# A change to a kernel

A Trainium2 kernel in raw Bass. Each change is traced through the code before it is run; then its result is given, and at the end why.

## The inputs

From the reference program:

~~~python
kernel_name = 'mk_adj_resnorm_d4_adj_r2_6f4469'
~~~

The reference program's inputs, by name, type and shape:

~~~text
x: float32 [8, 1024, 128]
adj: int32 [8, 1024, 1024]
L0_gnn_W: float32 [256, 128]
L0_gnn_b: float32 [128]
L1_gnn_W: float32 [128, 128]
L1_gnn_b: float32 [128]
L1_gnn_a: float32 [256]
L2_gnn_W: float32 [128, 128]
L2_gnn_a: float32 [256, 1]
L3_gnn_att_W: float32 [128, 128]
L3_gnn_W0: float32 [128, 128]
L3_gnn_b0: float32 [128]
L3_gnn_W1: float32 [128, 128]
L3_gnn_b1: float32 [128]
~~~

## The kernel

This version passes the check below. Parts that the changes do not touch are left out, as marked.

~~~python
import concourse.bass as bass
from concourse import mybir
from contextlib import ExitStack
F32 = mybir.dt.float32
BF16 = mybir.dt.bfloat16
I32 = mybir.dt.int32
U32 = mybir.dt.uint32
U8 = mybir.dt.uint8
ALU = mybir.AluOpType
ACT = mybir.ActivationFunctionType
AX = mybir.AxisListType
P = 128
# ... lines 13 to 15 left out
GROUP = 4
TOP = 32
# ... lines 18 to 20 left out
class Signal:
    def __init__(self, ctx, nc, name, per, unit=1, ahead=0):
        self.sem = ctx.enter_context(nc.semaphore(name))
        self.per, self.unit, self.ahead = per, unit, ahead
    def at(self, b, k):
        return b * (self.per * self.unit) + (k + self.ahead) * self.unit
    def raised_by(self, instruction):
        return instruction.then_inc(self.sem, self.unit)
class Steps:
    def __init__(self, eng):
        self.settle = eng.drain
    def done(self, instruction):
# ... lines 33 to 45 stand in the diff
    B, N, C = x.shape
    T = N // P
    PAIRS = T // 2
    G = N // GROUP
    GP = P // GROUP
    LOOPED = B - 2
# ... lines 52 to 56 left out
    with ExitStack() as ctx:
# ... lines 58 to 61 left out
        def signal(name, per, unit=1, ahead=0):
            return Signal(ctx, nc, name, per, unit, ahead)
        ident = sb("ident", [P, P])
        ident_bf = sb("ident_bf", [P, P], BF16)
        ones = sb("ones", [P, P])
        pack_w = sb("pack_w", [P, GP], BF16)
        group_key = sb("group_key", [P, G])
        w0_sb = sb("w0_sb", [P, 2, P])
        b0_row = sb("b0_row", [1, P])
# ... lines 71 to 82 left out
        adj_bf = sb("adj_bf", [P, 2, N], BF16)
        adj_u8 = [sb(f"adj_u8{i}", [P, T, N], U8) for i in range(2)]
        adj_t = [sb(f"adj_t{i}", [P, T, N], BF16) for i in range(2)]
# ... lines 86 to 89 left out
        keys = sb("keys", [P, 2, G])
# ... lines 91 to 94 left out
        members = sb("members", [P, 2, GROUP, TOP])
# ... lines 96 to 99 left out
        rows = sb("rows", [P, T, SAMPLES], U32)
        gathered = sb("gathered", [P, RING, SAMPLES * C])
        pooled = sb("pooled", [P, T, C])
        xs = [sb(f"xs{i}", [P, T, C]) for i in range(2)]
        xt = sb("xt", [P, N])
# ... lines 105 to 110 left out
        pooled_t = probs_t[:, 0, :]
# ... lines 112 to 115 left out
        head = xt[:, :].rearrange("p (t c) -> p t c", t=T)
# ... lines 117 to 139 left out
        turn = ps("turn", [P, T, P], BF16)
# ... lines 141 to 143 left out
        low, high = big[:, 0:N], big[:, N:2 * N]
        low_t = low.rearrange("p (t c) -> p t c", t=T)
        high_t = high.rearrange("p (t c) -> p t c", t=T)
        heads = big[:, :].rearrange("p (t c) -> p t c", t=T)
        side_t = side[:, :].rearrange("p (t c) -> p t c", t=T)
        halves = [slice(0, 512), slice(512, 1024)]
# ... lines 150 to 156 left out
        out_stored = signal("out_stored", 1, 16, ahead=1)
        adj_converted = signal("adj_converted", T)
        adj_narrowed = signal("adj_narrowed", T)
        adj_turned = signal("adj_turned", T)
        adj_t_ready = signal("adj_t_ready", T)
        packed_ready = signal("packed_ready", PAIRS)
        packed_read = signal("packed_read", PAIRS)
        rows_ready = signal("rows_ready", PAIRS)
# ... lines 165 to 175 stand in the diff
        x_normed = signal("x_normed", 4, ahead=1)
        x_normed2 = signal("x_normed2", 4)
        cols_psum = signal("cols_psum", 2)
# ... lines 179 to 206 left out
        att_tanh = signal("att_tanh", 2 * T, ahead=1)
# ... lines 208 to 211 left out
        loads = [(w0_sb[:, :, :], w0.rearrange("(h p) o -> p h o", p=P)),
                 (b0_row[:, :], b0.rearrange("(a c) -> a c", a=1)),
# ... lines 214 to 223 left out
        def _(sp):
            def load_adj(b, t):
                if not (isinstance(b, int) and b == 0 and t < 2):
                    sp.wait_ge(adj_narrowed.sem, adj_narrowed.at(b, t - 1))
                adj_loaded[t % 2].raised_by(sp.dma_start(adj_in[:, t % 2, :], adj_tiles[b, t]))
            def load_x(b, slot):
                if not (isinstance(b, int) and b < 2):
                    sp.wait_ge(out_stored.sem, out_stored.at(b - 1, 0))
                sp.dma_start(xs[slot][:, :, :], x_tiles[b]).then_inc(x_loaded[slot].sem, 16)
# ... lines 233 to 242 stand in the diff
            sp.sem_inc(out_stored.sem, out_stored.unit)
            for t in range(2):
                load_adj(0, t)
            for dst, src in loads:
                with nc.allow_non_contiguous_dma(reason="small weights"):
# ... lines 248 to 256 stand in the diff
            for b in range(LOOPED, B):
                graph(b, b % 2, False)
            sp.wait_ge(out_stored.sem, out_stored.at(B, 0))
        @block.gpsimd
        def _(pool):
            nc.gpsimd.memset(ident[:, :], 0.0).then_inc(consts, 1)
            nc.gpsimd.memset(pack_w[:, :], 0.0).then_inc(consts, 1)
            nc.gpsimd.memset(ones[:, :], 1.0).then_inc(consts, 1)
# ... lines 265 to 267 left out
            nc.gpsimd.affine_select(out=ident[:, :], in_=ident[:, :], compare_op=ALU.not_equal, fill=1.0,
# ... lines 269 to 276 left out
            def gather(b, t):
                if t % 2 == 0:
                    pool.wait_ge(rows_ready.sem, rows_ready.at(b, t // 2 + 1))
                if not (isinstance(b, int) and b == 0 and t < RING):
                    pool.wait_ge(rows_pooled.sem, rows_pooled.at(b, t - RING + 1))
                pool.sem_inc(gathers_begun, 1)
                for k in range(SAMPLES):
                    rows_gathered[t % RING].raised_by(pool.indirect_dma_start(
                        out=gathered[:, t % RING, k * C:(k + 1) * C], out_offset=None, in_=x_rows,
                        in_offset=bass.IndirectOffsetOnAxis(ap=rows[:, t, k:k + 1], axis=0),
                        bounds_check=B * N - 1, oob_is_err=False))
            for t in range(T):
                gather(0, t)
            with pool.Fori(1, B) as b:
                for t in range(T):
# ... lines 292 to 298 stand in the diff
                    act.wait_ge(adj_loaded[t % 2].sem, adj_loaded[t % 2].at(b, t // 2 + 1))
                    adj_converted.raised_by(nc.scalar.activation(
# ... lines 301 to 309 stand in the diff
                act.wait_ge(x_turned.sem, x_turned.at(b, layer + 1))
                xt_ready.raised_by(nc.scalar.activation(xt[:, :], low, ACT.Copy, accum_out=x_sum[:, 0:1]))
            def norm_half(b, slot, layer):
                act.wait_ge(norm_scale.sem, norm_scale.at(b, layer + 1))
                for t in range(T // 2, T):
                    if layer == 3 and t == T - 1:
                        act.wait_ge(x_normed.sem, x_normed.at(b, 4))
# ... lines 317 to 323 stand in the diff
                sum_ready.raised_by(nc.scalar.copy(value_sum[:, 0:C], side[0:1, 512:512 + C]))
                act.wait_ge(shifts_ready.sem, shifts_ready.at(b, layer))
                act.wait_ge(row_psum.sem, row_psum.at(b, layer))
                nc.scalar.activation(col_gain[:, :], col_gap[:, :], ACT.Exp, scale=NEG_SLOPE - 1.0,
                                     bias=col_shift[:, 0:1])
                row_gain_ready.raised_by(nc.scalar.activation(row_gain[:, :], low, ACT.Exp, scale=1.0 - NEG_SLOPE,
                                                              bias=row_shift[:, 0:1]))
                value_gain_ready.raised_by(nc.scalar.activation(
                    values[:, :, C:C + 1].rearrange("p t a -> p (t a)"), col_gap[:, :], ACT.Exp))
                act.wait_ge(value_gain_ready.sem, value_gain_ready.at(b, layer))
                act.wait_ge(z_psum.sem, z_psum.at(b, layer))
                for t in range(T):
# ... lines 336 to 342 stand in the diff
                    nc.scalar.activation(relu_part[:, t, :], heads[:, t, 0:C], ACT.Relu, scale=recip[:, t:t + 1])
                    last = nc.scalar.activation(exp_part[:, t, :], heads[:, t, 0:C], ACT.Exp,
# ... lines 345 to 367 stand in the diff
                act.wait_ge(xw_psum.sem, xw_psum.at(b, 1))
                xw_ready.raised_by(nc.scalar.copy(values[:, :, 0:C], low_t))
                for t in range(T + 2):
                    if t < T:
                        act.wait_ge(row_max.sem, row_max.at(b, t + 1))
                        if t >= 3:
                            act.wait_ge(att_turned.sem, att_turned.at(b, t - 2))
                        att_exp.raised_by(nc.scalar.activation(work[:, t % 3, :], (low, high)[t % 2], ACT.Exp,
                                                               bias=neg_max[:, t:t + 1]))
# ... lines 377 to 387 stand in the diff
                                                                scale=recip[:, t:t + 1]))
                    if step == 0:
                        act.wait_ge(y_turned.sem, y_turned.at(b, 1))
# ... lines 391 to 399 stand in the diff
            act.wait_ge(setup_psum, 1)
            for l in range(2):
                nc.scalar.copy(gat_wt[l][:, :], side[:, l * P:(l + 1) * P])
            nc.scalar.copy(score_bias[:, 0:1], side[:, 256:257])
            nc.scalar.mul(neg_score_bias[:, 0:1], side[:, 256:257], -1.0)
            nc.scalar.mul(score_bias[:, 1:2], side[:, 256:257], 0.0)
            nc.scalar.mul(neg_score_bias[:, 1:2], side[:, 256:257], 0.0).then_inc(setup_done, 1)
            act.wait_ge(setup_psum, 2)
            for l in range(2):
# ... lines 409 to 417 stand in the diff
            for b in range(LOOPED, B):
                graph(b, b % 2, False)
        @block.tensor
        def _(pe):
            def transposes(dst, src):
# ... lines 423 to 437 stand in the diff
                    pe.wait_ge(adj_t_ready.sem, adj_t_ready.at(b, t + 1))
                    for j in range(T):
                        last = nc.tensor.matmul(packed[:, t % 2, j * GP:(j + 1) * GP],
# ... lines 441 to 446 stand in the diff
                                            stop=bias_row is None)
                    if bias_row is not None:
                        last = nc.tensor.matmul(dst[:, t, :], ones[0:1, :], bias_row, start=False, stop=True)
                return last
            def turn_x(b, slot, layer):
                x_turned.raised_by(transposes(low, xs[slot]))
                pe.wait_ge(xt_ready.sem, xt_ready.at(b, layer + 1))
# ... lines 454 to 460 stand in the diff
                for t in range(T):
                    last = nc.tensor.matmul(side[:, 2 * t:2 * t + 2], xt[:, t * P:(t + 1) * P],
                                            gat_srow[l][:, :, 0], start=True, stop=True)
                cols_psum.raised_by(last)
                w = gat_wt[0] if l == 0 else gat_w[1]
                last = nc.tensor.matmul(side[0:1, 512:512 + C], x_sum[:, 0:1], w[:, :], start=True, stop=(l == 1))
                if l == 0:
                    last = nc.tensor.matmul(side[0:1, 512:512 + C], n_nodes[:, :], b1_row[:, :], start=False,
                                            stop=True)
                sum_psum.raised_by(last)
                for half in halves:
                    last = nc.tensor.matmul(low[:, half], gat_srow[l][:, 0, :], xt[:, half], start=True, stop=True)
                row_psum.raised_by(last)
                pe.wait_ge(lanes_ready.sem, lanes_ready.at(b, layer))
                pe.wait_ge(sum_ready.sem, sum_ready.at(b, layer))
                lanes_turned.raised_by(nc.tensor.transpose(side[0:2, 512:512 + P], lane_top[:, :], ident[:, :]))
                project(high_t, w[:, :], b1_row[:, :] if l == 0 else None, range(T // 2))
                pe.wait_ge(tops_ready.sem, tops_ready.at(b, layer))
                tops_spread.raised_by(nc.tensor.matmul(side[:, 1020:1022], ones[0:2, :], both_diag[:, :],
                                                       start=True, stop=True))
                z_psum.raised_by(project(high_t, w[:, :], b1_row[:, :] if l == 0 else None, range(T // 2, T)))
                pe.wait_ge(row_gain_ready.sem, row_gain_ready.at(b, layer))
                pe.wait_ge(z_ready.sem, z_ready.at(b, layer))
                for t in range(T):
                    nc.tensor.matmul(heads[:, t, 0:C + 1], iso_row[:, t * P:(t + 1) * P], value_sum[:, :],
                                     start=(t % 2 == 0), stop=False, skip_group_check=True)
                for j in range(T):
                    pe.wait_ge(gat_probs.sem, gat_probs.at(b, l * T + j + 1))
                    for t in range(T):
                        last = nc.tensor.matmul(heads[:, t, 0:C + 1], probs_t[:, j, t * P:(t + 1) * P],
                                                values[:, j, :], start=False, stop=(j == T - 1),
# ... lines 492 to 503 stand in the diff
                x_turned.raised_by(transposes(low, xs[slot]))
                pe.wait_ge(rows_ready.sem, rows_ready.at(b, PAIRS))
                for t in range(T):
# ... lines 507 to 528 stand in the diff
                    last = nc.tensor.matmul(high[:, half], watt_sb[:, :], xt[:, half], start=True, stop=True)
                q_psum.raised_by(last)
                xw_psum.raised_by(project(low_t, w3_sb[0][:, :], b3_row[0][:, :]))
                pe.wait_ge(q_ready.sem, q_ready.at(b, 1))
                pe.wait_ge(xw_ready.sem, xw_ready.at(b, 1))
                for t in range(T + 2):
                    if t < T:
                        if t >= 2:
                            pe.wait_ge(att_exp.sem, att_exp.at(b, t - 1))
                        for half in halves:
                            last = nc.tensor.matmul((low, high)[t % 2][:, half], queries[:, t * P:(t + 1) * P],
                                                    xt[:, half], start=True, stop=True)
                        logits_psum.raised_by(last)
                    if t >= 2:
                        pe.wait_ge(att_masked.sem, att_masked.at(b, t - 1))
                        if t >= 3:
                            pe.wait_ge(att_t_ready.sem, att_t_ready.at(b, t - 2))
                        for m in range(T):
# ... lines 547 to 556 stand in the diff
                        if t % 4 == 3:
                            att_heads.raised_by(last)
                    if step == 0:
                        pe.wait_ge(att_tanh.sem, att_tanh.at(b, T))
                        y_turned.raised_by(transposes(high, head))
# ... lines 562 to 569 stand in the diff
            for l in range(2):
                nc.tensor.transpose(side[:, l * P:(l + 1) * P], gat_w[l][:, :], ident[:, :])
# ... lines 572 to 576 left out
            for l in range(2):
                w = gat_w[0] if l == 0 else gat_wt[1]
                for h in range(2):
                    last = nc.tensor.matmul(high[:, (2 * l + h) * P:(2 * l + h + 1) * P], w[:, :],
# ... lines 581 to 589 stand in the diff
            for b in range(LOOPED, B):
                graph(b, b % 2, False)
        @block.vector
        def _(dve):
            steps = Steps(dve)
            done, settle, link = steps.done, steps.settle, steps.link
            def bc(ap, shape):
                return ap.to_broadcast(shape)
            def top_32(dst, src):
                for k in range(0, TOP, 8):
# ... lines 600 to 602 left out
                                                         in_values=src[i], imm_value=0.0))
                        settle()
# ... lines 605 to 611 stand in the diff
                nc.vector.tensor_scalar(connected[slot][:, two], degree[slot][:, two], 0.0, None, ALU.is_gt)
                nc.vector.tensor_scalar(pool_floor[slot][:, two], degree[slot][:, two], float(SAMPLES), LOWEST,
                                        ALU.is_gt, ALU.mult)
                for i in range(2):
                    done(nc.vector.scalar_tensor_tensor(out=keys[:, i, :], in0=packed[:, i, :], scalar=0.0,
                                                        in1=group_key[:, :], op0=ALU.is_gt, op1=ALU.mult))
                settle()
# ... lines 619 to 624 stand in the diff
                for bit in range(GROUP):
                    done(nc.vector.tensor_scalar(top_bit[:, bit, :, :], top_int[:, :, :], bit, 1,
                                                 ALU.logical_shift_right, ALU.bitwise_and))
                settle()
                for bit in range(GROUP):
                    done(nc.vector.scalar_tensor_tensor(out=members[:, :, bit, :], in0=top_base[:, :, :],
                                                        scalar=float(bit), in1=top_bit[:, bit, :, :],
                                                        op0=ALU.subtract, op1=ALU.mult))
                settle()
                top_32(top_members, [members[:, i, :, :].rearrange("p g k -> p (g k)") for i in range(2)])
                first = top_members[:, :, 0:SAMPLES]
                link(nc.vector.scalar_tensor_tensor(out=missing[:, :, :], in0=first, scalar=0.0,
                                                    in1=bc(top_members[:, :, 0:1], [P, 2, SAMPLES]),
                                                    op0=ALU.is_equal, op1=ALU.mult))
                link(nc.vector.tensor_tensor(row_f[:, :, :], missing[:, :, :], first, ALU.add))
                link(nc.vector.tensor_scalar(row_f[:, :, :], row_f[:, :, :], -1.0, float(N), ALU.mult, ALU.add))
                rows_ready.raised_by(nc.vector.tensor_scalar(rows[:, two, :], row_f[:, :, :], float(N - 1),
                                                             row_base[:, 0:1], ALU.min, ALU.add))
                if pair == PAIRS - 1:
                    dve.wait_ge(rows_ready.sem, rows_ready.at(b, PAIRS))
                    link(nc.vector.tensor_scalar(row_base[:, :], row_base[:, :], float(N), None, ALU.add))
            def pool_tile(b, slot, t):
                ring = rows_gathered[t % RING]
                dve.wait_ge(ring.sem, ring.at(b, (t // RING + 1) * SAMPLES))
                if t == 0 and not (isinstance(b, int) and b == 0):
                    dve.wait_ge(pooled_turned.sem, pooled_turned.at(b, 0))
                link(nc.vector.tensor_reduce(
                    pooled[:, t, :], gathered[:, t % RING, :].rearrange("p (k c) -> p c k", k=SAMPLES), AX.X, ALU.max))
# ... lines 653 to 658 stand in the diff
                settle()
                for t in range(T):
                    done(nc.vector.bn_aggr(moments[:, t, :], stats[:, t, :]))
                settle()
                link(nc.vector.tensor_scalar(spread[:, :], moments[:, :, 1], EPS, None, ALU.add))
                link(nc.vector.tensor_scalar(guess[:, :], spread[:, :].bitcast(I32), 1, None,
                                             ALU.logical_shift_right))
                link(nc.vector.tensor_scalar(rstd[:, :].bitcast(I32), guess[:, :], -1.0, RSQRT_GUESS,
                                             ALU.mult, ALU.add))
                for _ in range(3):
                    link(nc.vector.tensor_tensor(error[:, :], rstd[:, :], rstd[:, :], ALU.mult))
                    link(nc.vector.scalar_tensor_tensor(out=error[:, :], in0=error[:, :], scalar=-0.5,
                                                        in1=spread[:, :], op0=ALU.mult, op1=ALU.mult))
                    link(nc.vector.scalar_tensor_tensor(out=rstd[:, :], in0=error[:, :], scalar=1.5,
                                                        in1=rstd[:, :], op0=ALU.add, op1=ALU.mult))
                norm_scale.raised_by(nc.vector.scalar_tensor_tensor(
                    out=offset[:, :], in0=moments[:, :, 0], scalar=-1.0, in1=rstd[:, :],
                    op0=ALU.mult, op1=ALU.mult))
                for t in range(T // 2):
# ... lines 678 to 684 stand in the diff
                lanes_ready.raised_by(nc.vector.tensor_reduce(lane_top[:, :], cols, AX.X, ALU.max))
                dve.wait_ge(lanes_turned.sem, lanes_turned.at(b, layer))
                link(nc.vector.tensor_reduce(both_top[:, :], side[0:2, 512:512 + P], AX.X, ALU.max))
                tops_ready.raised_by(nc.vector.tensor_scalar(both_diag[:, :], ident[0:2, 0:2], both_top[:, 0:1],
                                                             None, ALU.mult))
                dve.wait_ge(tops_spread.sem, tops_spread.at(b, layer))
                link(nc.vector.tensor_scalar(neg_top[:, :], side[:, 1021:1022], -1.0, neg_score_bias[:, l:l + 1],
                                             ALU.mult, ALU.add))
                done(nc.vector.tensor_scalar(col_gap[:, :], cols[:, 1, :], score_bias[:, l:l + 1], neg_top[:, 0:1],
                                             ALU.add, ALU.add))
                link(nc.vector.tensor_scalar(crest[:, :], side[:, 1020:1021], neg_top[:, 0:1], 0.0,
                                             ALU.subtract, ALU.max))
                nc.vector.tensor_scalar(row_shift[:, :], crest[:, :], neg_top[:, 0:1], NEG_SLOPE - 1.0,
                                        ALU.add, ALU.mult)
                shifts_ready.raised_by(nc.vector.tensor_scalar(col_shift[:, :], crest[:, :], NEG_SLOPE - 1.0, None,
                                                               ALU.mult))
                dve.wait_ge(row_gain_ready.sem, row_gain_ready.at(b, layer))
                for j in range(T):
# ... lines 703 to 709 stand in the diff
                for h in range(2):
                    tiles = slice(4 * h, 4 * h + 4)
                    dve.wait_ge(elu_ready.sem, elu_ready.at(b, 2 * l + h + 1))
                    link(nc.vector.scalar_tensor_tensor(out=xs[slot][:, tiles, :], in0=relu_part[:, tiles, :],
                                                        scalar=-1.0, in1=xs[slot][:, tiles, :],
                                                        op0=ALU.add, op1=ALU.add))
                    link(nc.vector.scalar_tensor_tensor(out=xs[slot][:, tiles, :], in0=exp_part[:, tiles, :],
                                                        scalar=1.0, in1=xs[slot][:, tiles, :],
# ... lines 718 to 737 stand in the diff
                        row_max.raised_by(nc.vector.tensor_reduce(neg_max[:, t:t + 1], (low, high)[t % 2], AX.X,
                                                                  ALU.max, negate=True))
                    if t >= 1:
                        dve.wait_ge(att_exp.sem, att_exp.at(b, t))
                        att_masked.raised_by(nc.vector.scalar_tensor_tensor(
                            out=work[:, (t - 1) % 3, :], in0=adj_u8[slot][:, t - 1, :],
                            scalar=isolated[slot][:, t - 1:t], in1=work[:, (t - 1) % 3, :],
                            op0=ALU.add, op1=ALU.mult, accum_out=row_sum[:, t - 1:t]))
# ... lines 746 to 757 stand in the diff
                    nc.vector.tensor_copy(gat_arep[l][:, h, :], bc(gat_a[l][:, h:h + 1], [P, P]))
            nc.vector.tensor_copy(b1_rep, bc(b1_col[:, 0:1], [P, P])).then_inc(reps_ready, 1)
# ... lines 760 to 770 stand in the diff
                graph(two * 2 + 1, 1, True)
            for b in range(LOOPED, B):
# ... lines 773 to 775 left out
def kernel(**inputs):
# ... lines 777 to 782 left out
    for name in _INS:
        a = _np.ascontiguousarray(inputs[name])
        arrays[f"in_{name}_dram"] = a
        args.append(nc.dram_tensor(f"in_{name}_dram", a.shape, _mybir.dt.from_np(a.dtype), kind="ExternalInput").ap())
    out = nc.dram_tensor("out_0_dram", inputs["x"].shape, _mybir.dt.float32, kind="ExternalOutput").ap()
# ... lines 788 to 790 left out
~~~

## The check

Each version is built for the chip and then run in the instruction-level simulator with its race detector on. The run must end, and the outputs must be finite and agree with the reference within bounds. A version can fail by a data race, a semaphore race, a deadlock, NaN or inf, wrong values, a read of memory that it has not written, or a refusal by the build. The simulator fills memory that was never written with NaN and refuses most reads of bytes that still belong to an earlier tile. The race detector takes semaphore waits and drains, with what follows from them, as order. Queue order serves between TensorE's matmuls and transposes, except in the row-tile case below; on another engine it does not order a compute instruction's write after an earlier compute instruction's read, whatever the distance. It also counts as data races, when nothing orders them, two engines on one PSUM bank and 32-partition quadrant, reads included; two matmuls from different row tiles of one tiling mode into one bank and quadrant; and two Pool instructions in which different Q7 cores both read or both write the same 16 partitions, the cores being counted from each operand's start partition. A wait on an engine's compute instruction covers its earlier compute instructions. Most reads of SBUF or PSUM bytes last written under another tensor's name are refused, padding included.

## Change 1, to the kernel above

~~~diff
--- before.py
+++ after.py
@@ -33,13 +33,15 @@
         pass
     def link(self, instruction):
         self.settle()
-FEED = {1: [(1, 1)], 3: [(1, 2)], 5: [(1, 3)], 8: [(2, 0)]}
-SIDE = {2: [("search", 1, 1), ("pool", 1, 0)],
-        4: [("search", 1, 2), ("pool", 1, 1)],
-        5: [("pool", 1, 2)],
-        6: [("search", 1, 3), ("pool", 1, 3)],
-        7: [("pool", 1, 4)],
-        8: [("pool", 1, 5), ("search", 2, 0), ("pool", 1, 6), ("pool", 1, 7)]}
+FEED = {0: (1, 2), 1: (1, 3), 2: (2, 0), 3: (2, 1)}
+SIDE = {"layer 0": [("keys", 1, 1), ("members", 1, 1)],
+        "gat 1": [("keys", 1, 2)],
+        "gat 1 heads": [("pool", 1, 0), ("members", 1, 2)],
+        "gat 2": [("keys", 1, 3), ("pool", 1, 1)],
+        "gat 2 heads": [("members", 1, 3), ("pool", 1, 2)],
+        "attention": [("pool", 1, 3), ("pool", 1, 4)],
+        "steps": [("keys", 2, 0), ("members", 2, 0), ("pool", 1, 5)],
+        "end": [("pool", 1, 6), ("pool", 1, 7)]}
 def exists(b, ahead, graphs, in_loop):
     return in_loop or b + ahead < graphs
 def build_graph_layers(nc, x, adj, w0, b0, w1, b1, a1, w2, a2, watt, w3a, b3a, w3b, b3b, out):
@@ -165,11 +167,11 @@
         rows_gathered = [signal(f"rows_gathered{i}", T // RING * SAMPLES, 16) for i in range(RING)]
         gathers_begun = ctx.enter_context(nc.semaphore("gathers_begun"))
         rows_pooled = signal("rows_pooled", T)
-        pooled_turned = signal("pooled_turned", 1)
-        pooled_t_ready = signal("pooled_t_ready", 1)
+        pooled_turned = signal("pooled_turned", 2)
+        pooled_t_ready = signal("pooled_t_ready", 2)
         x_turned = signal("x_turned", 4)
         xt_ready = signal("xt_ready", 4)
-        sage_psum = signal("sage_psum", 1)
+        sage_psum = signal("sage_psum", 2)
         iso_turned = signal("iso_turned", 1)
         iso_ready = signal("iso_ready", 1)
         norm_scale = signal("norm_scale", 4)
@@ -233,10 +235,10 @@
             def graph(b, slot, in_loop):
                 if exists(b, 1, B, in_loop):
                     load_x(b + 1, 1 - slot)
-                    for t in range(2, T):
+                    for t in range(6, T):
                         load_adj(b + 1, t)
                 if exists(b, 2, B, in_loop):
-                    for t in range(2):
+                    for t in range(6):
                         load_adj(b + 2, t)
                 sp.wait_ge(x_normed2.sem, x_normed2.at(b, 4))
                 out_stored.raised_by(sp.dma_start(out_tiles[b], xs[slot][:, :, :]))
@@ -248,9 +250,9 @@
                     sp.dma_start(dst, src).then_inc(weights, 16)
             for t in range(2, T):
                 load_adj(0, t)
-            for t in range(2):
+            load_x(0, 0)
+            for t in range(6):
                 load_adj(1, t)
-            load_x(0, 0)
             with sp.Fori(0, LOOPED // 2) as two:
                 graph(two * 2, 0, True)
                 graph(two * 2 + 1, 1, True)
@@ -292,7 +294,7 @@
                     gather(b, t)
         @block.scalar
         def _(act):
-            def feed(b, slot, pair, reused):
+            def convert(b, slot, pair, reused=False):
                 if pair == 0 and reused:
                     act.wait_ge(att_masked.sem, att_masked.at(b - 2, T))
                 for t in (2 * pair, 2 * pair + 1):
@@ -301,9 +303,17 @@
                         adj_bf[:, t % 2, :], adj_in[:, t % 2, :], ACT.Copy,
                         accum_out=degree[slot][:, t:t + 1]))
                     adj_narrowed.raised_by(nc.scalar.copy(adj_u8[slot][:, t, :], adj_in[:, t % 2, :]))
-                for t in (2 * pair, 2 * pair + 1):
-                    act.wait_ge(adj_turned.sem, adj_turned.at(b, t + 1))
-                    adj_t_ready.raised_by(nc.scalar.copy(adj_t[slot][:, :, t * P:(t + 1) * P], turn[:, :, :]))
+            def take_turned(b, slot, t):
+                act.wait_ge(adj_turned.sem, adj_turned.at(b, t + 1))
+                adj_t_ready.raised_by(nc.scalar.copy(adj_t[slot][:, :, t * P:(t + 1) * P], turn[:, :, :]))
+            def feed(b, slot, layer, part, in_loop):
+                ahead, pair = FEED[layer]
+                if exists(b, ahead, B, in_loop):
+                    if part == 0:
+                        convert(b + ahead, (slot + ahead) % 2, pair, ahead == 2)
+                    else:
+                        for t in (2 * pair, 2 * pair + 1):
+                            take_turned(b + ahead, (slot + ahead) % 2, t)
             def take_xt(b, layer):
                 if layer == 0 and not (isinstance(b, int) and b == 0):
                     act.wait_ge(x_normed.sem, x_normed.at(b, 0))
@@ -317,7 +327,7 @@
                     last = nc.scalar.activation(xs[slot][:, t, :], xs[slot][:, t, :], ACT.Identity,
                                                 scale=rstd[:, t:t + 1], bias=offset[:, t:t + 1])
                 x_normed2.raised_by(last)
-            def gat(b, slot, layer, between):
+            def gat(b, slot, layer, in_loop):
                 l = layer - 1
                 take_xt(b, layer)
                 act.wait_ge(sum_psum.sem, sum_psum.at(b, layer))
@@ -336,7 +346,8 @@
                     last = nc.scalar.activation(values[:, t, 0:C], high_t[:, t, :], ACT.Copy,
                                                 scale=values[:, t, C:C + 1])
                 z_ready.raised_by(last)
-                between()
+                if layer == 1:
+                    feed(b, slot, layer, 0, in_loop)
                 for t in range(T):
                     if t % 2 == 0:
                         act.wait_ge(gat_recip.sem, gat_recip.at(b, (l * T + t) // 2 + 1))
@@ -345,23 +356,21 @@
                                                 scale=recip[:, t:t + 1])
                     if t % 4 == 3:
                         elu_ready.raised_by(last)
+                if layer == 1:
+                    feed(b, slot, layer, 1, in_loop)
                 norm_half(b, slot, layer)
             def graph(b, slot, in_loop):
-                def point(n):
-                    for ahead, pair in FEED.get(n, []):
-                        if exists(b, ahead, B, in_loop):
-                            feed(b + ahead, (slot + ahead) % 2, pair, ahead == 2)
                 take_xt(b, 0)
-                act.wait_ge(pooled_turned.sem, pooled_turned.at(b, 1))
-                pooled_t_ready.raised_by(nc.scalar.copy(pooled_t, high))
                 act.wait_ge(iso_turned.sem, iso_turned.at(b, 1))
                 iso_ready.raised_by(nc.scalar.copy(iso_row[:, :], side[0:1, :]))
+                for h in range(2):
+                    act.wait_ge(pooled_turned.sem, pooled_turned.at(b, h + 1))
+                    pooled_t_ready.raised_by(nc.scalar.copy(pooled_t[:, halves[h]], high[:, halves[h]]))
+                feed(b, slot, 0, 0, in_loop)
+                feed(b, slot, 0, 1, in_loop)
                 norm_half(b, slot, 0)
-                point(1)
-                gat(b, slot, 1, lambda: point(2))
-                point(3)
-                gat(b, slot, 2, lambda: point(4))
-                point(5)
+                gat(b, slot, 1, in_loop)
+                gat(b, slot, 2, in_loop)
                 take_xt(b, 3)
                 act.wait_ge(q_psum.sem, q_psum.at(b, 1))
                 q_ready.raised_by(nc.scalar.mul(queries[:, :], high, float(C) ** -0.5))
@@ -377,11 +386,13 @@
                     if t >= 2:
                         act.wait_ge(att_turned.sem, att_turned.at(b, t - 1))
                         att_t_ready.raised_by(nc.scalar.copy(probs_t[:, :, (t - 2) * P:(t - 1) * P], side_t))
-                point(6)
+                feed(b, slot, 2, 0, in_loop)
                 act.wait_ge(recip_ready.sem, recip_ready.at(b, 1))
                 for step in range(2):
                     src = (low_t, high_t)[step]
                     for t in range(T):
+                        if step == 0 and t % 4 == 0 and exists(b, 2, B, in_loop):
+                            take_turned(b + 2, slot, 2 * FEED[2][1] + t // 4)
                         if t % 4 == 0:
                             act.wait_ge(att_heads.sem, att_heads.at(b, 2 * step + t // 4 + 1))
                         att_tanh.raised_by(nc.scalar.activation(head[:, t, :], src[:, t, :], ACT.Tanh,
@@ -391,9 +402,9 @@
                         y_ready.raised_by(nc.scalar.copy(xt[:, :], high))
                         act.wait_ge(xw_psum.sem, xw_psum.at(b, 2))
                         xw_ready.raised_by(nc.scalar.copy(values[:, :, 0:C], low_t))
-                        point(7)
+                        feed(b, slot, 3, 0, in_loop)
+                feed(b, slot, 3, 1, in_loop)
                 norm_half(b, slot, 3)
-                point(8)
             act.wait_ge(consts, N_CONST)
             att_tanh.raised_by(nc.scalar.copy(ident_bf[:, :], ident[:, :]))
             nc.scalar.copy(group_key[:, :], group_key_i).then_inc(setup_done, 1)
@@ -409,9 +420,10 @@
                 last = nc.scalar.copy(gat_srow[l][:, :, :], high[:, l * 2 * P:(l + 1) * 2 * P].rearrange(
                     "p (h c) -> p h c", h=2))
             last.then_inc(setup_done, 1)
-            for pair in range(PAIRS):
-                feed(0, 0, pair, False)
-            feed(1, 1, 0, False)
+            for b, pair in [(0, pair) for pair in range(PAIRS)] + [(1, 0), (1, 1)]:
+                convert(b, b, pair)
+                for t in (2 * pair, 2 * pair + 1):
+                    take_turned(b, b, t)
             with act.Fori(0, LOOPED // 2) as two:
                 graph(two * 2, 0, True)
                 graph(two * 2 + 1, 1, True)
@@ -423,15 +435,14 @@
                 for t in range(T):
                     last = nc.tensor.transpose(dst[:, t * P:(t + 1) * P], src[:, t, :], ident[:, :])
                 return last
-            def feed(b, slot, pair):
-                for t in (2 * pair, 2 * pair + 1):
-                    pe.wait_ge(adj_converted.sem, adj_converted.at(b, t + 1))
-                    if not (isinstance(b, int) and b == 0 and t == 0):
-                        pe.wait_ge(adj_t_ready.sem, adj_t_ready.at(b, t))
-                    for j in range(T):
-                        last = nc.tensor.transpose(turn[:, j, :], adj_bf[:, t % 2, j * P:(j + 1) * P],
-                                                   ident_bf[:, :])
-                    adj_turned.raised_by(last)
+            def turn_adj(b, slot, t):
+                pe.wait_ge(adj_converted.sem, adj_converted.at(b, t + 1))
+                if not (isinstance(b, int) and b == 0 and t == 0):
+                    pe.wait_ge(adj_t_ready.sem, adj_t_ready.at(b, t))
+                for j in range(T):
+                    last = nc.tensor.transpose(turn[:, j, :], adj_bf[:, t % 2, j * P:(j + 1) * P], ident_bf[:, :])
+                adj_turned.raised_by(last)
+            def pack(b, slot, pair):
                 if not (isinstance(b, int) and b == 0 and pair == 0):
                     pe.wait_ge(packed_read.sem, packed_read.at(b, pair))
                 for t in (2 * pair, 2 * pair + 1):
@@ -441,6 +452,14 @@
                                                 adj_t[slot][:, j, t * P:(t + 1) * P], pack_w[:, :],
                                                 start=True, stop=True)
                 packed_ready.raised_by(last)
+            def feed_pair(b, slot, pair):
+                turn_adj(b, slot, 2 * pair)
+                turn_adj(b, slot, 2 * pair + 1)
+                pack(b, slot, pair)
+            def feed(b, slot, layer, in_loop):
+                ahead, pair = FEED[layer]
+                if exists(b, ahead, B, in_loop):
+                    feed_pair(b + ahead, (slot + ahead) % 2, pair)
             def project(dst, w, bias_row, tiles=range(T)):
                 for t in tiles:
                     last = nc.tensor.matmul(dst[:, t, :], xt[:, t * P:(t + 1) * P], w, start=True,
@@ -454,7 +473,7 @@
             def normed(b, layer):
                 pe.wait_ge(x_normed.sem, x_normed.at(b, layer))
                 pe.wait_ge(x_normed2.sem, x_normed2.at(b, layer))
-            def gat(b, slot, layer, between):
+            def gat(b, slot, layer, in_loop):
                 l = layer - 1
                 normed(b, layer)
                 turn_x(b, slot, layer)
@@ -492,12 +511,9 @@
                                                 skip_group_check=True)
                         if j == T - 1 and t % 2 == 1:
                             gat_heads.raised_by(last)
-                between()
+                if layer == 1:
+                    feed(b, slot, layer, in_loop)
             def graph(b, slot, in_loop):
-                def point(n):
-                    for ahead, pair in FEED.get(n, []):
-                        if exists(b, ahead, B, in_loop):
-                            feed(b + ahead, (slot + ahead) % 2, pair)
                 pe.wait_ge(x_loaded[slot].sem, x_loaded[slot].at(b, 2 - slot))
                 if not (isinstance(b, int) and b == 0):
                     pe.wait_ge(att_tanh.sem, att_tanh.at(b, 0))
@@ -507,22 +523,27 @@
                     last = nc.tensor.transpose(side[0:1, t * P:(t + 1) * P], isolated[slot][:, t:t + 1],
                                                ident[:, :])
                 iso_turned.raised_by(last)
-                pe.wait_ge(rows_pooled.sem, rows_pooled.at(b, T))
-                pooled_turned.raised_by(transposes(high, pooled))
                 pe.wait_ge(xt_ready.sem, xt_ready.at(b, 1))
-                pe.wait_ge(pooled_t_ready.sem, pooled_t_ready.at(b, 1))
-                for t in range(T):
-                    nodes = slice(t * P, (t + 1) * P)
-                    nc.tensor.matmul(low_t[:, t, :], xt[:, nodes], w0_sb[:, 0, :], start=True, stop=False)
-                    nc.tensor.matmul(low_t[:, t, :], pooled_t[:, nodes], w0_sb[:, 1, :], start=False, stop=False)
-                    last = nc.tensor.matmul(low_t[:, t, :], ones[0:1, :], b0_row[:, :], start=False, stop=True)
-                sage_psum.raised_by(last)
-                point(1)
+                for t in range(T):
+                    nc.tensor.matmul(low_t[:, t, :], xt[:, t * P:(t + 1) * P], w0_sb[:, 0, :],
+                                     start=(t % 4 == 0), stop=False, skip_group_check=True)
+                    nc.tensor.matmul(low_t[:, t, :], ones[0:1, :], b0_row[:, :], start=False, stop=False,
+                                     skip_group_check=True)
+                for h in range(2):
+                    tiles = range(4 * h, 4 * h + 4)
+                    pe.wait_ge(rows_pooled.sem, rows_pooled.at(b, 4 * h + 4))
+                    for t in tiles:
+                        last = nc.tensor.transpose(high[:, t * P:(t + 1) * P], pooled[:, t, :], ident[:, :])
+                    pooled_turned.raised_by(last)
+                    pe.wait_ge(pooled_t_ready.sem, pooled_t_ready.at(b, h + 1))
+                    for t in tiles:
+                        last = nc.tensor.matmul(low_t[:, t, :], pooled_t[:, t * P:(t + 1) * P], w0_sb[:, 1, :],
+                                                start=False, stop=True, skip_group_check=True)
+                    sage_psum.raised_by(last)
+                feed(b, slot, 0, in_loop)
                 pe.wait_ge(iso_ready.sem, iso_ready.at(b, 1))
-                gat(b, slot, 1, lambda: point(2))
-                point(3)
-                gat(b, slot, 2, lambda: point(4))
-                point(5)
+                gat(b, slot, 1, in_loop)
+                gat(b, slot, 2, in_loop)
                 normed(b, 3)
                 turn_x(b, slot, 3)
                 for half in halves:
@@ -547,10 +568,16 @@
                             last = nc.tensor.transpose(side_t[:, m, :], work[:, (t - 2) % 3, m * P:(m + 1) * P],
                                                        ident[:, :])
                         att_turned.raised_by(last)
-                point(6)
                 pe.wait_ge(att_t_ready.sem, att_t_ready.at(b, T))
                 for step in range(2):
                     for t in range(T):
+                        if step == 0 and exists(b, 2, B, in_loop):
+                            if t == 3:
+                                turn_adj(b + 2, slot, 2 * FEED[2][1])
+                            if t == 5:
+                                turn_adj(b + 2, slot, 2 * FEED[2][1] + 1)
+                            if t == 7:
+                                pack(b + 2, slot, FEED[2][1])
                         for m in range(T):
                             last = nc.tensor.matmul((low_t, high_t)[step][:, t, :], probs_t[:, m, t * P:(t + 1) * P],
                                                     values[:, m, 0:C], start=(m == 0), stop=(m == T - 1))
@@ -562,8 +589,7 @@
                         pe.wait_ge(y_ready.sem, y_ready.at(b, 1))
                         xw_psum.raised_by(project(low_t, w3_sb[1][:, :], b3_row[1][:, :]))
                         pe.wait_ge(xw_ready.sem, xw_ready.at(b, 2))
-                        point(7)
-                point(8)
+                feed(b, slot, 3, in_loop)
             pe.wait_ge(weights, WEIGHTS_IN)
             pe.wait_ge(consts, N_CONST)
             pe.wait_ge(reps_ready, 1)
@@ -581,9 +607,8 @@
                                             gat_arep[l][:, h, :], start=True, stop=True)
             last.then_inc(setup_psum, 1)
             pe.wait_ge(setup_done, 3)
-            for pair in range(PAIRS):
-                feed(0, 0, pair)
-            feed(1, 1, 0)
+            for b, pair in [(0, pair) for pair in range(PAIRS)] + [(1, 0), (1, 1)]:
+                feed_pair(b, b, pair)
             with pe.Fori(0, LOOPED // 2) as two:
                 graph(two * 2, 0, True)
                 graph(two * 2 + 1, 1, True)
@@ -605,7 +630,7 @@
                     for i in range(2):
                         done(nc.vector.max(dst[:, i, k:k + 8], src[i]))
                     settle()
-            def search(b, slot, pair):
+            def find_keys(b, slot, pair):
                 two = slice(2 * pair, 2 * pair + 2)
                 dve.wait_ge(packed_ready.sem, packed_ready.at(b, pair + 1))
                 nc.vector.tensor_scalar(isolated[slot][:, two], degree[slot][:, two], 0.0, None, ALU.is_equal)
@@ -619,6 +644,8 @@
                 packed_read.raised_by(nc.vector.tensor_tensor(keys[:, :, :], keys[:, :, :], packed[:, :, :], ALU.add))
                 settle()
                 top_32(top_keys, [keys[:, i, :] for i in range(2)])
+            def find_members(b, slot, pair):
+                two = slice(2 * pair, 2 * pair + 2)
                 link(nc.vector.tensor_copy(top_int[:, :, :], top_keys[:, :, :]))
                 done(nc.vector.tensor_scalar(top_base[:, :, :], top_int[:, :, :], GROUP, 2,
                                              ALU.logical_shift_right, ALU.logical_shift_left))
@@ -653,6 +680,11 @@
                 rows_pooled.raised_by(nc.vector.tensor_scalar(
                     pooled[:, t, :], pooled[:, t, :], connected[slot][:, t:t + 1], pool_floor[slot][:, t:t + 1],
                     ALU.mult, ALU.max))
+            def side_work(b, slot, place, in_loop):
+                stages = {"keys": find_keys, "members": find_members, "pool": pool_tile}
+                for stage, ahead, i in SIDE[place]:
+                    if exists(b, ahead, B, in_loop):
+                        stages[stage](b + ahead, (slot + ahead) % 2, i)
             def layer_norm(slot):
                 for t in range(T):
                     done(nc.vector.bn_stats(stats[:, t, :], xs[slot][:, t, :]))
@@ -678,7 +710,8 @@
                     last = nc.vector.tensor_scalar(xs[slot][:, t, :], xs[slot][:, t, :], moments[:, t, 0:1],
                                                    rstd[:, t:t + 1], ALU.subtract, ALU.mult)
                 x_normed.raised_by(last)
-            def gat(b, slot, layer, between):
+            def gat(b, slot, layer, in_loop):
+                side_work(b, slot, f"gat {layer}", in_loop)
                 l = layer - 1
                 dve.wait_ge(cols_psum.sem, cols_psum.at(b, layer))
                 cols = side[:, 0:2 * T].rearrange("p (t h) -> p h t", h=2)
@@ -703,7 +736,7 @@
                     gat_probs.raised_by(nc.vector.scalar_tensor_tensor(
                         out=probs_t[:, j, :], in0=row_gain[:, :], scalar=col_gain[:, j:j + 1],
                         in1=adj_t[slot][:, j, :], op0=ALU.max, op1=ALU.mult))
-                between()
+                side_work(b, slot, f"gat {layer} heads", in_loop)
                 for t in range(0, T, 2):
                     dve.wait_ge(gat_heads.sem, gat_heads.at(b, (l * T + t) // 2 + 1))
                     gat_recip.raised_by(nc.vector.reciprocal(recip[:, t:t + 2], heads[:, t:t + 2, C]))
@@ -718,20 +751,16 @@
                                                         op0=ALU.min, op1=ALU.add))
                 layer_norm(slot)
             def graph(b, slot, in_loop):
-                def point(n):
-                    for kind, ahead, i in SIDE.get(n, []):
-                        if exists(b, ahead, B, in_loop):
-                            (search if kind == "search" else pool_tile)(b + ahead, (slot + ahead) % 2, i)
                 flat = xs[slot][:, :, :].rearrange("p t c -> p (t c)")
-                dve.wait_ge(sage_psum.sem, sage_psum.at(b, 1))
-                link(nc.vector.scalar_tensor_tensor(out=flat, in0=low, scalar=0.0, in1=flat,
-                                                    op0=ALU.max, op1=ALU.add))
+                side_work(b, slot, "layer 0", in_loop)
+                for h in range(2):
+                    dve.wait_ge(sage_psum.sem, sage_psum.at(b, h + 1))
+                    link(nc.vector.scalar_tensor_tensor(out=flat[:, halves[h]], in0=low[:, halves[h]], scalar=0.0,
+                                                        in1=flat[:, halves[h]], op0=ALU.max, op1=ALU.add))
                 layer_norm(slot)
-                point(1)
-                gat(b, slot, 1, lambda: point(2))
-                point(3)
-                gat(b, slot, 2, lambda: point(4))
-                point(5)
+                gat(b, slot, 1, in_loop)
+                gat(b, slot, 2, in_loop)
+                side_work(b, slot, "attention", in_loop)
                 for t in range(T + 1):
                     if t < T:
                         dve.wait_ge(logits_psum.sem, logits_psum.at(b, t + 1))
@@ -746,12 +775,11 @@
                         settle()
                 dve.wait_ge(att_masked.sem, att_masked.at(b, T))
                 recip_ready.raised_by(nc.vector.reciprocal(recip[:, :], row_sum[:, :]))
-                point(6)
-                point(7)
+                side_work(b, slot, "steps", in_loop)
                 dve.wait_ge(att_tanh.sem, att_tanh.at(b, 2 * T))
                 link(nc.vector.tensor_tensor(flat, flat, head[:, :, :].rearrange("p t c -> p (t c)"), ALU.add))
                 layer_norm(slot)
-                point(8)
+                side_work(b, slot, "end", in_loop)
             dve.wait_ge(weights, WEIGHTS_IN)
             for l in range(2):
                 for h in range(2):
@@ -760,11 +788,10 @@
             x_normed.raised_by(nc.vector.memset(row_base[:, :], 0.0))
             settle()
             dve.wait_ge(setup_done, 3)
-            for pair in range(PAIRS):
-                search(0, 0, pair)
+            for b, pair in [(0, pair) for pair in range(PAIRS)] + [(1, 0)]:
+                find_keys(b, b, pair)
+                find_members(b, b, pair)
             for t in range(T):
-                if t == T - 2:
-                    search(1, 1, 0)
                 pool_tile(0, 0, t)
             with dve.Fori(0, LOOPED // 2) as two:
                 graph(two * 2, 0, True)
~~~

### Trace

1. The diff, in order.
 - FEED and SIDE are re-keyed, and search is split into "keys" and "members".
 - `pooled_turned`, `pooled_t_ready` and `sage_psum` go from 1 to 2 per graph.
 - SP: tiles 6 and 7 of b+1 and 0 to 5 of b+2 are loaded per graph; the prologue loads six tiles of graph 1 after `load_x(0, 0)`.
 - ACT: feed splits into `convert` (`adj_in`, `adj_bf`, `adj_u8`, `degree`) and `take_turned` (`turn`, `adj_t`), with new places; `pooled_t` is copied by halves; the prologue feeds (1,0) and (1,1).
 - PE: `turn_adj`, `pack`, new places inside step 0; layer 0 accumulates in `low` by halves.
 - DVE: `find_keys`, `find_members`, `side_work`; ReLU-add by halves; the prologue runs (1,0) before any `pool_tile(0, t)`.

2. Does the layer 0 accumulation keep its partial sums? `start=(t % 4 == 0)` marks tiles 0 and 4. `low` is 1024 fp32, so tiles 0-3 fill one 2 KiB bank and 4-7 the next. The Trainium skill's PSUM page says a first matmul clears the written-bits of the whole bank on its quadrants, and later unflagged ones overwrite where clear and add where set. Tiles 1-3 therefore overwrite, then bias and pooled products add. The pooled transposes go to `high`, other banks. Sums survive.

3. Can DVE read a bank PE is writing? `sage_psum` 2b+1 follows tiles 0-3; DVE then reads `low[:, halves[0]]` while PE writes only `high` and the second `low` bank. The second half waits 2b+2. ACT reads `high` half 0 before PE matmuls through `pooled_t_ready.at(b, h + 1)`. PE wrote `low` only after `xt_ready.at(b, 1)`. Closed by these waits.

4. Do the doubled counts match their users? `pool_tile` waits `pooled_turned.at(b, 0)` = 2b, both halves of every earlier graph. `rows_pooled.at(b, 4 * h + 4)` gives 8b+4 and 8b+8; SIDE pools tiles 0 to 7 of b+1 in order. Consistent.

5. Do the loads and feeds stall? Load (1,5) waits `adj_narrowed.at(1, 4)` = 12, met by the prologue's tiles 0-3 of graph 1. In graph b, tile 6 of b+1 waits for tile 4 narrowed (layer 0), tile 0 of b+2 for tile 6 (gat 1), tile 2 for tile 0 (after attention), tile 5 for tile 3 (feed 3). Each narrowing occurs in the same graph before SP's `x_normed2` wait can matter. At b=B-2 only tiles 6 and 7 load, and at B-1 none. No cycle.

6. Can step 0 deadlock? ACT at t=0 waits for tile 0 turned, which PE issues at its t=3; ACT then frees `turn`. PE raises `att_heads` 1 after t=3, ACT does four tanh, then at t=4 waits for tile 1, which PE issues at t=5 after `adj_t_ready` for tile 0. PE's pack at t=7 waits for tile 1 taken and for keys (1,3), done in gat 2. DVE keys (2,0) waits that pack; PE's last feed waits keys (2,0). The chain runs forward.

7. Is adjacency state of slot b overwritten early by b+2? `convert` at pair 0 waits `att_masked.at(b - 2, T)`, called with b+2, so all eight masks of graph b are done; `adj_t` was read earlier by DVE in gat. `find_keys(2,0)` writes `isolated` after DVE's own `att_masked.at(b, T)` wait. Closed.

8. Does `top_keys` survive between the split stages? The order is keys and members 1; keys 2, members 2; keys 3, members 3; keys and members (2,0). No second keys falls between a pair. The lines defining some scratch buffers are left out; nothing printed reuses them.

9. Are `rows` overwritten before the gathers have read them, in steady state? Members (2,0) in "steps" writes `rows[:, 0:2, :]`. Tiles 0 and 1 of b+1 were pooled at "gat 1 heads" and "gat 2", each after `dve.wait_ge(ring.sem, ...)`, which means their gathers completed. Members (1,1) at "layer 0" follows graph b's pools in the previous graph. Ordered in the loop.

10. And in the prologue? The new list is (0,0), (0,1), (0,2), (0,3), (1,0), each with keys and members, and only then `for t in range(T): pool_tile(0, 0, t)`. Members (0,0) writes `rows[:, 0:2, :]` and raises `rows_ready` to 1. The Pool queue then issues `gather(0, 0)` and `gather(0, 1)`, whose DMAs read `ap=rows[:, t, k:k + 1]`. Members (1,0) again has `two` = 0:2 and writes `rows[:, two, :]` of the same single buffer, raising `rows_ready` to 5.
 What stands between? DVE waits `packed_ready.at(1, 1)` = 5, which PE reaches through ACT conversion and `packed_read`, none depending on a gather. The `rows_ready.at(0, PAIRS)` wait at pair 3 is DVE's own count. `gathers_begun` is only incremented in the printed lines, and even that precedes the gathers. The removed text had `if t == T - 2: search(1, 1, 0)`, after pools 0 to 5 had waited on `rows_gathered`; that order for tiles 0 and 1 is gone.

11. Could elapsed time order it? Four rounds of top-32 work pass between the two writes, and the gathers probably read first, but the detector takes waits and drains. A DVE drain says nothing of Pool's reads. The Trainium skill's DMA page makes the full completion semaphore the ordering available, and DVE has not waited on it. The write to `rows` tiles 0 and 1 is unordered with the earlier index reads.

12. Weighing: PSUM, feeds and steady-state reuse close. The one fault is the prologue's early members (1,0), present on every schedule as an unordered read and write of `rows`. Since the gathers likely finish early, values could well be right; the detector should report the race first. The forecast is a data race.

Verdict before the run: it fails with a data race (chance of passing: 5 in 100).

### Result

The version failed with a data race.

~~~text
RaceCondition: Single-core race (core 0)
WRITE(rows) without proper synchronization with prior op READ(rows) that updates rows_gathered0 to 16, but this WRITE only waited on rows_gathered0 >= 0.
Prior Instruction I-319 :  PL DMACopy out=[dt.float32@gathered_set:[[12800, 128], [1, 128]]] in=[dt.float32@in_x_dram_set:[[128, 8192], [1, 128]], dt.uint32@rows_set:[[200, 128], [1, 1]], R[Pool_val_8191_317]] queue=qPoolDynamic mode=Copy oob_is_err=False cce_op=AluOpType.bypass single_packet=False ant_dge_precooked=False  update:S[rows_gathered0]+=16
Current Instruction I-6152 : DVE TensorScalarPtr out=[dt.uint32@rows_set:[[200, 128], [1, 50]]] in=[dt.float32@row_f_set:[[50, 128], [1, 50]], 1023, dt.float32@row_base_set:[[1, 128], [1, 1]]] op0=AluOpType.min reverse0=False op1=AluOpType.add reverse1=False apply_transpose=False is_tensor_scalar_addr=False is_scalar_tensor_tensor=False is_tensor_tensor_scan=False negate_second_output=False  update:S[rows_ready]++1
~~~

## Trying a fix

Step 10 found this. Its DVE write by members (1,0) is I-6152, raising `rows_ready`; its index read by a tile 0 gather is I-319, raising `rows_gathered0` to 16. The wait value 0 shows that no `pool_tile` wait precedes the write. Members (1,0) must follow pools 0 and 1.

~~~diff
--- before.py
+++ after.py
@@ -789,8 +789,11 @@
             settle()
             dve.wait_ge(setup_done, 3)
-            for b, pair in [(0, pair) for pair in range(PAIRS)] + [(1, 0)]:
-                find_keys(b, b, pair)
-                find_members(b, b, pair)
+            for pair in range(PAIRS):
+                find_keys(0, 0, pair)
+                find_members(0, 0, pair)
+            find_keys(1, 1, 0)
             for t in range(T):
+                if t == T - 2:
+                    find_members(1, 1, 0)
                 pool_tile(0, 0, t)
             with dve.Fori(0, LOOPED // 2) as two:
~~~

Pools 0 to 5 now wait for their gathers before `find_members(1, 1, 0)` writes `rows[:, 0:2, :]`. `find_keys(1, 1, 0)` stays early, so PE's pack (1,1) gets its `packed_read` without waiting for a gather, and all counts stay the same. No pool touches `top_keys` in the printed lines. The risk is a second fault that the race hid, in the split stages, layer 0 halves or step 0 feeds; printed waits order those. Chance of passing: 86 in 100.

The patched version passed the check.

The run confirms that the patch cures the race and that moving `find_members(1, 1, 0)` alone suffices; it was not run on a chip. The patch gives up the overlap of members (1,0) with the early gathers. Pools 2 to 5 come before it without need. The first cause's "must follow pools 0 and 1" is too strict: DVE waits for the completion of all gathers of tiles 0 and 1 would do.

## Why change 1 failed

The deciding rule is the check's: waits and drains count as order. The Trainium skill's DMA page likewise makes the completion semaphore the available ordering. Before the change, the waits inside `pool_tile` 0 and 1 protected `rows[:, 0:2, :]`, since `search(1, 1, 0)` stood at `t == T - 2`. A chip is exposed too: a late gather would take graph 1's indices for graph 0. How likely that is was not measured.

The trace in hindsight. The forecast was right, and step 10 decided it; steps 10 and 11 hold. Step 3's sentence that PE wrote `low` only after `xt_ready.at(b, 1)` is true of the accumulating matmuls alone: the transposes that raise `x_turned` write `low` before that wait. Step 8 leans on left-out scratch definitions, and step 2 on the left-out placement of `big`. Step 11's "the gathers probably read first" is a guess about timing that the result does not settle. The patched version keeps the changes to PSUM, the feeds and the steady-state stages, and its pass settles those steps under the check.

To carry over. When work for a later graph, in a prologue or in a loop, is moved ahead of the consumers of an earlier one, check each single buffer it rewrites for asynchronous readers, such as the index operand of a gather, and find the completion wait that the old position supplied.
